# A change to a kernel

A Trainium2 kernel in raw Bass. Each change is traced through the code before it is run; then its result is given, and at the end why.

## The inputs

The reference program's inputs, by name, type and shape:

~~~text
x: float32 [4096, 256]
src: int32 [65536]
dst: int32 [65536]
edge_attr_16: float32 [65536, 16]
edge_weight: float32 [65536]
L0_gnn_vn_emb0: float32 [256]
L0_gnn_We: float32 [5, 16, 256]
L0_gnn_be: float32 [5, 256]
L0_gnn_W1: float32 [5, 256, 512]
L0_gnn_b1: float32 [5, 512]
L0_gnn_W2: float32 [5, 512, 256]
L0_gnn_b2: float32 [5, 256]
L0_gnn_bn_g: float32 [5, 256]
L0_gnn_bn_b: float32 [5, 256]
L0_gnn_bn_m: float32 [5, 256]
L0_gnn_bn_v: float32 [5, 256]
L0_gnn_Wv1: float32 [4, 256, 256]
L0_gnn_bv1: float32 [4, 256]
L0_gnn_vn_g: float32 [4, 256]
L0_gnn_vn_b: float32 [4, 256]
L0_gnn_vn_m: float32 [4, 256]
L0_gnn_vn_v: float32 [4, 256]
L0_gnn_Wv2: float32 [4, 256, 256]
L0_gnn_bv2: float32 [4, 256]
L1_gnn_W_rel: float32 [256, 256]
L1_gnn_b_rel: float32 [256]
L1_gnn_W_root: float32 [256, 256]
L1_gnn_gamma: float32 [256]
L1_gnn_beta: float32 [256]
L2_gnn_W: float32 [256, 256]
L2_gnn_att_src: float32 [8, 32]
L2_gnn_att_dst: float32 [8, 32]
L2_gnn_bias: float32 [256]
L3_gnn_W1: float32 [256, 256]
L3_gnn_b1: float32 [256]
L3_gnn_W2: float32 [256, 256]
L3_gnn_b2: float32 [256]
L3_gnn_W3: float32 [256, 256]
L3_gnn_b3: float32 [256]
~~~

## The kernel

This version passes the check below. Parts that the changes do not touch are left out, as marked.

~~~python
import numpy as np
import concourse.bass as bass
from concourse import mybir
from contextlib import ExitStack
F32 = mybir.dt.float32
I32 = mybir.dt.int32
ALU = mybir.AluOpType
ACT = mybir.ActivationFunctionType
AX = mybir.AxisListType
P = 128
N = 4096
D = 256
E = 65536
FE = 16
L = 5
DH = 2 * D
HEADS = 8
C = D // HEADS
NB = N // P
NT = E // P
U = 8
NO = NT // U
OB = 4
NG = NO // OB
RING = OB * U
MT = P // 8
GR = RING // MT
PARTS = P // FE
GW = D + HEADS
AW = D + HEADS + 1
RW = AW + 3
EPS = 1e-5
BIG = 1e38
BF16 = mybir.dt.bfloat16
PLAIN, MESSAGE, WEIGHTED = range(3)
DVE, PE = mybir.EngineType.DVE, mybir.EngineType.PE
def build(nc, x, src, dst, edge_attr, edge_weight, vn_emb0, We, be, W1, b1, W2, b2, bn_g, bn_b, bn_m, bn_v,
# ... lines 38 to 40 left out
    with ctx:
        def sb(name, shape, dt=F32):
            return ctx.enter_context(nc.sbuf_tensor(name, shape, dt))
        def pb(name, shape):
            return ctx.enter_context(nc.psum_tensor(name, shape, F32))
        def sem(name):
            return ctx.enter_context(nc.semaphore(name))
        node_table = nc.dram_tensor("node_table", [N, D], F32, kind="Internal").ap()
        att_table = nc.dram_tensor("att_table", [N, GW], F32, kind="Internal").ap()
        score_table = nc.dram_tensor("score_table", [N, HEADS], F32, kind="Internal").ap()
        stack_table = nc.dram_tensor("stack_table", [NO * P, U * P], BF16, kind="Internal").ap()
        range_scratch = nc.dram_tensor("range_scratch", [NO, 2], I32, kind="Internal").ap()
        H = sb("H", [P, NB * D])
        AGG = sb("AGG", [P, NB * AW])
        Y = sb("Y", [P, NB * D])
# ... lines 56 to 59 left out
        S = sb("S", [P, U, P])
# ... lines 61 to 111 left out
        ST = stk_f[:, U * P:3 * U * P // 2].bitcast(BF16)
# ... lines 113 to 115 left out
        cand = sb("cand", [P, U, HEADS])
        cmax = sb("cmax", [P, HEADS])
        psE = pb("psE", [P, 4 * 512])
        psA = pb("psA", [P, 512])
        psT = pb("psT", [P, 512])
        psO = pb("psO", [P, 512])
# ... lines 122 to 126 left out
        onehot_ready = sem("onehot_ready")
        onehot_used = sem("onehot_used")
        unit_added = sem("unit_added")
        stk_in = [sem(f"stk_in{n}") for n in range(OB)]
        encoded = sem("encoded")
# ... lines 132 to 163 left out
        parts_seen = sem("parts_seen")
        nd = nc.vector.alloc_register("units_dve")
        npe = nc.tensor.alloc_register("units_pe")
        na_dve, nb_dve = (nc.vector.alloc_register(f"n{c}_dve") for c in "ab")
# ... lines 168 to 171 left out
        cnt_pe = [nc.tensor.alloc_register(f"cnt{q}_pe") for q in range(2)]
        last_blk = nc.vector.alloc_register("last_block")
        def flat(ap):
            return ap.rearrange("p a b -> p (a b)")
        def copied(o, i):
            return nc.vector.tensor_scalar(o, i, 1.0, None, ALU.mult)
        def row_bcast(ap):
            return ap.partition_broadcast(P)
        def span_of(eng, h):
            v = eng.value_load(span_row[0:1, bass.ds(2 * h, 1)], min_val=NB, max_val=NB * NB + NB - 1)
            lo = nc.s_assert_within(v & (NB - 1), 0, NB - 1,
                                    skip_runtime_bounds_check_because="the low bits")
            cnt = nc.s_assert_within(v >> (NB.bit_length() - 1), 1, NB,
                                     skip_runtime_bounds_check_because="1 to NB blocks")
            return eng.snap(lo), eng.snap(cnt)
        def units(eng, lo, cnt, unit):
            unit(lo, True)
            with eng.If(cnt > 1):
                with eng.Fori(1, cnt) as j:
                    unit(nc.s_assert_within(lo + j, 0, NB - 1,
                                            skip_runtime_bounds_check_because="lo + cnt <= NB") if lo is not None
                         else None, False)
        def one_hots(dve, h, blk, c, g):
            dve.wait_ge(onehot_used, c + 4 * g + 4)
            nc.vector.scalar_tensor_tensor(
                S[:, 4 * g:4 * g + 4, :], iota[:, :].unsqueeze(1).to_broadcast([P, 4, P]),
                block_start[:, bass.ds(blk, 1)],
                dst_f[:, bass.ds(U * h + 4 * g, 4)].unsqueeze(2).to_broadcast([P, 4, P]), ALU.add, ALU.is_equal
            ).then_inc(onehot_ready, 4)
        def past_max(k):
            return isinstance(k, int) and k > L + 1
        def idx_barrier(pool, n):
            pool.wait_ge(idx_ready, n + 1)
            pool.sem_inc(idx_seen, 1)
# ... lines 206 to 218 left out
        def edge_pass(kind, k, l=0, loads=None, first_work=None):
            with nc.Block() as block:
                @block.sync
                def _(sp):
                    seen = loads(sp) if loads else None
                    if kind == MESSAGE:
                        with sp.Fori(0, NG) as i:
                            for ob in range(OB):
                                o = NO * l + OB * i + ob
                                sp.wait_ge(encoded, U * (o + 1))
                                sp.dma_start(stk[:, ob, :], stack_table[bass.ds((OB * i + ob) * P, P), :]
                                             ).then_inc(stk_in[ob], 16)
                    if seen:
                        seen(sp)
                @block.gpsimd
                def _(pool):
                    gather_rows(pool, k, node_table, D)
                @block.tensor
                def _(pe):
                    if first_work:
                        first_work[0](pe)
                    def encode(i, ob):
                        o = NO * l + OB * i + ob
                        pe.wait_ge(stk_in[ob], 16 * (NG * l + i + 1))
                        for u in range(U):
                            if u % 2 == 0:
                                pe.wait_ge(pre_added, U * o + u + 2)
                            nc.tensor.matmul(psE[:, D * u:D * u + D], stk[:, ob, P * u:P * u + P],
                                             we_stk[:, :], start=True, stop=True).then_inc(encoded, 1)
                    if kind == MESSAGE:
                        encode(0, 0)
                    with pe.Fori(0, NG) as i:
                        for ob in range(OB):
# ... lines 252 to 258 left out
                            cnt = pe.value_load(span_row[0:1, bass.ds(2 * h + 1, 1)], min_val=1, max_val=NB)
                            def unit(_, first):
                                c = pe.snap(npe)
                                pe.wait_ge(unit_added, c + 2 * U)
                                for u in range(U):
                                    q = U * ob + u
                                    if first:
                                        if kind in (MESSAGE, WEIGHTED):
                                            pe.wait_ge(message, NT * k + U * h + u + 1)
                                        else:
                                            pe.wait_ge(gathered[q], 16 * (NG * k + i + 1))
                                    if u % 4 == 0:
                                        pe.wait_ge(onehot_ready, c + u + 4)
                                    nc.tensor.matmul(psA[:, 0:D], S[:, u, :], ring[:, q, 0:D],
                                                     start=(u == 0), stop=(u == U - 1)).then_inc(onehot_used, 1)
                                pe.reg_add(npe, npe, U)
                            units(pe, None, cnt, unit)
                            pe.drain().then_inc(octet_free, 1)
                @block.scalar
# ... lines 278 to 294 left out
                def _(dve):
                    nc.vector.memset(AGG[:, :], 0.0)
                    nc.vector.memset(psA[:, 0:D], 0.0)
                    dve.reg_mov(last_blk, 0)
                    dve.drain()
                    if first_work:
                        first_work[2](dve)
                    def add_sums():
                        b = nc.s_assert_within(dve.snap(last_blk), 0, NB - 1,
                                               skip_runtime_bounds_check_because="a unit's block")
                        a = AGG[:, bass.ds(b * AW, D)]
                        return nc.vector.tensor_tensor(a, a, psA[:, 0:D], ALU.add)
                    with dve.Fori(0, NG) as i:
                        for ob in range(OB):
# ... lines 309 to 311 left out
                            def messages():
                                for u in range(U):
                                    q = U * ob + u
                                    dve.wait_ge(gathered[q], 16 * (NG * k + i + 1))
                                    if u % 2 == 0:
                                        dve.wait_ge(encoded, U * o + u + 2 + OB * U)
                                    nc.vector.tensor_tensor(ring[:, q, 0:D], ring[:, q, 0:D],
                                                            psE[:, D * u:D * u + D], ALU.add).then_inc(pre_added, 1)
                            def unit(blk, first):
                                c = dve.snap(nd)
                                if first and kind == MESSAGE:
                                    messages()
                                one_hots(dve, h, blk, c, 0)
                                dve.wait_ge(onehot_used, c + U)
                                dve.wait_ge(unit_added, c + U)
                                add_sums().then_inc(unit_added, U)
                                one_hots(dve, h, blk, c, 1)
                                dve.reg_mov(last_blk, blk)
                                dve.reg_add(nd, nd, U)
                            units(dve, lo, cnt, unit)
                    c = dve.snap(nd)
                    dve.wait_ge(onehot_used, c + U)
                    dve.wait_ge(unit_added, c + U)
                    add_sums()
        def max_pass(k):
            with nc.Block() as block:
                @block.gpsimd
                def _(pool):
                    with pool.Fori(0, NG) as i:
                        for g in range(GR):
                            r = slice(MT * g, MT * g + MT)
                            pool.wait_ge(scoresT, GR * i + g + 1)
                            nc.gpsimd.tensor_copy(idx[:, r], src_i[:, bass.ds(RING * i + MT * g, MT)]
                                                  ).then_inc(idx_ready, 1)
                            idx_barrier(pool, NO * k + GR * i + g)
                            for q in range(MT * g, MT * g + MT):
                                nc.gpsimd.indirect_dma_start(
                                    gs[:, HEADS * q:HEADS * q + HEADS], None, score_table,
                                    bass.IndirectOffsetOnAxis(ap=idx[:, q:q + 1], axis=0)).then_inc(gathered[q], 16)
                @block.tensor
                def _(pe):
                    with pe.Fori(0, NG) as i:
                        for g in range(GR):
                            n = GR * i + g
                            for q in range(MT * g, MT * g + MT):
                                pe.wait_ge(gathered[q], 16 * (NG * k + i + 1))
                            pe.wait_ge(d16_ready, n + 1)
                            nc.tensor.transpose(psE[:, 0:P], gs[:, P * g:P * g + P], ident[:, :])
                            nc.tensor.transpose(psE[:, 512:512 + P], d16[:, :], ident[:, :]).then_inc(scoresT, 1)
                            pe.wait_ge(runs_ready, n + 1)
                            nc.tensor.transpose(psE[:, 1024:1024 + P], run[:, :], ident[:, :])
                            nc.tensor.transpose(psE[:, 1536:1536 + P], last[:, :], ident[:, :]).then_inc(runsT, 1)
                            pe.wait_ge(picks_ready, n + 1)
                            for half in range(2):
                                cnt = pe.value_load(span_row[0:1, bass.ds(2 * (2 * n + half) + 1, 1)],
                                                    min_val=1, max_val=NB)
                                def unit(_, first):
                                    c = pe.snap(npe)
                                    pe.wait_ge(unit_added, c + U)
                                    for u in range(U):
                                        if u % 4 == 0:
                                            pe.wait_ge(onehot_ready, c + u + 4)
                                        nc.tensor.matmul(psA[:, (HEADS + 1) * u:(HEADS + 1) * (u + 1)], S[:, u, :],
                                                         picks[:, U * half + u, :], start=True, stop=True
                                                         ).then_inc(onehot_used, 1)
                                    pe.reg_add(npe, npe, U)
                                units(pe, None, cnt, unit)
                                pe.drain().then_inc(octet_free, 1)
                @block.vector
                def _(dve):
                    nc.vector.memset(DTp[:, 0:P], -1.0)
                    nc.vector.memset(DTp[:, 2 * P:3 * P], -2.0)
                    nc.vector.memset(GTp[:, 0:P], 0.0)
                    nc.vector.tensor_copy(a_max[:, :, :], a_src[:, :, :])
                    dve.drain()
                    uns = dve.value_load(unsorted_i[0:1, 0:1], min_val=0, max_val=1)
                    am = flat(a_max[:, :, :])
                    GT, DT = GTp[:, P:2 * P], DTp[:, P:2 * P]
                    with dve.Fori(0, 2 * NG if GR == 2 else NG) as n:
                        dve.wait_ge(scoresT, n + 2)
                        copied(d16[:, :].rearrange("p (q h) -> p q h", h=HEADS),
                               dst_f[:, bass.ds(MT * n, MT)].unsqueeze(2).to_broadcast([P, MT, HEADS])
                               ).then_inc(d16_ready, 1)
                        dve.wait_ge(scoresT, n + 3)
                        nc.vector.tensor_copy(GT, psE[:, 0:P])
                        nc.vector.tensor_copy(DT, psE[:, 512:512 + P])
                        dve.drain()
                        with dve.If(uns > 0):
                            nc.vector.tensor_copy(run[:, :], GT)
                            nc.vector.memset(last[:, :], 1.0)
                            dve.drain()
                            with dve.Fori(1, P) as s:
                                nc.vector.tensor_tensor(pen[:, :], DT, DTp[:, bass.ds(P - s, P)], ALU.is_equal)
                                dve.drain()
                                nc.vector.tensor_scalar(pen[:, :], pen[:, :], 1.0, BIG, ALU.subtract, ALU.mult)
                                dve.drain()
                                nc.vector.tensor_tensor(pen[:, :], pen[:, :], GTp[:, bass.ds(P - s, P)], ALU.add)
                                dve.drain()
                                nc.vector.tensor_tensor(run[:, :], run[:, :], pen[:, :], ALU.max)
                                dve.drain()
                                nc.vector.tensor_tensor(pen[:, :], DT, DTp[:, bass.ds(s + P, P)], ALU.not_equal)
                                dve.drain()
                                nc.vector.tensor_tensor(last[:, :], last[:, :], pen[:, :], ALU.mult)
                                dve.drain()
                        with dve.Else():
                            nc.vector.tensor_tensor(pen[:, :], DT, DTp[:, P - 1:2 * P - 1], ALU.not_equal)
                            nc.vector.tensor_tensor(last[:, :], DT, DTp[:, P + 1:2 * P + 1], ALU.not_equal)
                            dve.drain()
                            nc.vector.tensor_scalar(pen[:, :], pen[:, :], -BIG, None, ALU.mult)
                            dve.drain()
                            nc.vector.tensor_tensor_scan(run[:, :], pen[:, :], GT, -BIG, ALU.add, ALU.max)
                            dve.drain()
                        nc.vector.tensor_tensor(run[:, :], run[:, :], last[:, :], ALU.mult).then_inc(runs_ready, 1)
                        dve.wait_ge(runsT, n + 1)
                        nc.vector.tensor_copy(picks[:, :, 0:HEADS],
                                              psE[:, 1024:1024 + P].rearrange("p (q h) -> p q h", h=HEADS))
                        nc.vector.tensor_copy(picks[:, :, HEADS:HEADS + 1],
                                              psE[:, 1536:1536 + P].rearrange("p (q h) -> p q h", h=HEADS)[:, :, 0:1]
                                              ).then_inc(picks_ready, 1)
                        for half in range(2):
                            h = 2 * n + half
                            lo, cnt = span_of(dve, h)
                            def unit(blk, first):
                                c = dve.snap(nd)
                                one_hots(dve, h, blk, c, 0)
                                one_hots(dve, h, blk, c, 1)
                                dve.wait_ge(onehot_used, c + 2 * U)
                                pv = psA[:, 0:(HEADS + 1) * U].rearrange("p (u h) -> p u h", u=U)
                                nc.vector.tensor_scalar(cand[:, :, :], pv[:, :, HEADS:HEADS + 1].to_broadcast(
                                    [P, U, HEADS]), 1.0, BIG, ALU.subtract, ALU.mult)
                                dve.drain()
                                nc.vector.tensor_tensor(cand[:, :, :], cand[:, :, :], pv[:, :, 0:HEADS], ALU.add)
                                dve.drain()
                                nc.vector.tensor_reduce(cmax[:, :], cand[:, :, :].rearrange("p u h -> p h u"),
                                                        AX.X, ALU.max)
                                dve.drain()
                                a = am[:, bass.ds(blk * HEADS, HEADS)]
                                nc.vector.tensor_tensor(a, a, cmax[:, :], ALU.max)
                                dve.drain().then_inc(unit_added, U)
                                dve.reg_add(nd, nd, U)
                            units(dve, lo, cnt, unit)
        def attend_pass(k):
            W = 3 * 2 * HEADS
            found = small[:, 0:U * 2 * HEADS].rearrange("p (u h) -> p u h", u=U)
            zeros = stk_f[:, 3 * U * P // 2:2 * U * P].bitcast(BF16)[:, 0:U * W]
            turnedS = [psE[:, 512 * g:512 * g + 256].bitcast(BF16) for g in range(2)]
            def high(ap):
                return ap.bitcast(BF16).rearrange("p (e two) -> p e two", two=2)[:, :, 1:2].rearrange("p e o -> p (e o)")
            def in_range(b):
                return nc.s_assert_within(b, 0, NB - 1, skip_runtime_bounds_check_because="a block of the octet")
            def next_octet(eng, i, ob, look_up):
                if ob < OB - 1:
                    look_up(i, ob + 1)
                else:
                    with eng.If(i < NG - 1):
                        look_up(nc.s_assert_within(i + 1, 0, NG - 1,
                                                   skip_runtime_bounds_check_because="i < NG - 1"), 0)
            def one_hot(dve, q, h, b, g):
                return nc.vector.scalar_tensor_tensor(
                    S_of[q][:, 4 * g:4 * g + 4, :], iota[:, :].unsqueeze(1).to_broadcast([P, 4, P]),
                    block_start[:, bass.ds(b, 1)],
                    dst_f[:, bass.ds(U * h + 4 * g, 4)].unsqueeze(2).to_broadcast([P, 4, P]), ALU.add, ALU.is_equal)
            with nc.Block() as block:
                @block.gpsimd
                def _(pool):
                    gather_rows(pool, k, att_table, GW)
                @block.tensor
                def _(pe):
                    pe.reg_mov(na_pe, 0)
                    pe.reg_mov(nb_pe, 0)
                    pe.reg_mov(nx_pe, 0)
                    def look_up(i, ob):
                        h = OB * i + ob
                        lo, cnt = span_of(pe, h)
                        pe.reg_mov(cnt_pe[ob % 2], cnt)
                        def unit(b, first):
                            c = pe.snap(na_pe)
                            for g in range(2):
                                pe.wait_ge(a_made, c + 4 * g + 4)
                                pe.wait_ge(a_copied, c + 4 * g + 4)
                                for u in range(4 * g, 4 * g + 4):
                                    ins = nc.tensor.transpose(turnedS[g][:, P * (u % 4):P * (u % 4) + P],
                                                              high(S_of[ob][:, u, :]), ident_b[:, :])
                                ins.then_inc(a_turned, 4)
                            if first:
                                if not (isinstance(h, int) and h == 0):
                                    pe.wait_ge(logits, h)
                                nc.tensor.matmul(psO[:, 0:U * W], zeros[:, 0:P], zeros, start=True, stop=False)
                            for g in range(2):
                                pe.wait_ge(a_copied, c + U + 4 * g + 4)
                                for u in range(4 * g, 4 * g + 4):
                                    ins = nc.tensor.matmul(psO[:, W * u:W * (u + 1)], ST[:, P * u:P * u + P],
                                                           flat(tgt[:, :, :])[:, bass.ds(b * W, W)],
                                                           start=False, stop=False)
                                ins.then_inc(a_found, 4)
                            pe.reg_add(na_pe, na_pe, U)
                        units(pe, lo, cnt, unit)
                        nc.tensor.matmul(psO[:, 0:U * W], zeros[:, 0:P], zeros, start=False, stop=True).then_inc(octet_found, 1)
                    pe.wait_ge(zeros_ready, 1)
                    look_up(0, 0)
                    with pe.Fori(0, NG) as i:
                        for ob in range(OB):
                            h = OB * i + ob
                            next_octet(pe, i, ob, look_up)
                            def unit(_, first):
                                c = pe.snap(nb_pe)
                                pe.wait_ge(b_added, c + 2 * U)
                                for u in range(U):
                                    if first:
                                        pe.wait_ge(weighed, U * h + u + 1)
                                    elif u % 4 == 0:
                                        pe.wait_ge(b_made, pe.snap(nx_pe) + u + 4)
                                    nc.tensor.matmul(psA[:, 0:AW], S_of[ob][:, u, :],
                                                     ring[:, U * ob + u, 0:AW],
                                                     start=(u == 0), stop=(u == U - 1)).then_inc(b_used, 1)
                                if not first:
                                    pe.reg_add(nx_pe, nx_pe, U)
                                pe.reg_add(nb_pe, nb_pe, U)
                            units(pe, None, pe.snap(cnt_pe[ob % 2]), unit)
                            pe.drain().then_inc(octet_free, 1)
                @block.scalar
                def _(act):
                    act.reg_mov(na_act, 0)
                    def look_up(i, ob):
                        h = OB * i + ob
                        cnt = act.value_load(span_row[0:1, bass.ds(2 * h + 1, 1)], min_val=1, max_val=NB)
                        def unit(_, first):
                            c = act.snap(na_act)
                            for g in range(2):
                                act.wait_ge(a_turned, c + U + 4 * g + 4)
                                act.wait_ge(a_found, c + 4 * g + 4)
                                nc.scalar.copy(ST[:, 512 * g:512 * g + 512], turnedS[g]).then_inc(a_copied, 4)
                            act.reg_add(na_act, na_act, U)
                        units(act, None, cnt, unit)
                    look_up(0, 0)
                    with act.Fori(0, NG) as i:
# ... lines 548 to 553 left out
                def _(dve):
                    nc.vector.memset(zeros, 0.0).then_inc(zeros_ready, 1)
                    nc.vector.memset(AGG[:, :], 0.0)
                    nc.vector.memset(psA[:, 0:AW], 0.0)
                    dve.reg_mov(last_blk, 0)
                    dve.reg_mov(na_dve, 0)
                    dve.reg_mov(nb_dve, 0)
                    dve.drain()
                    def add_sums():
                        c = dve.snap(nb_dve)
                        dve.wait_ge(b_used, c + 2 * U)
                        dve.wait_ge(b_added, c + U)
                        a = AGG[:, bass.ds(in_range(dve.snap(last_blk)) * AW, AW)]
                        nc.vector.tensor_tensor(a, a, psA[:, 0:AW], ALU.add).then_inc(b_added, U)
                    def look_up(i, ob):
                        h = OB * i + ob
                        lo, cnt = span_of(dve, h)
                        dve.reg_mov(hi_dve[ob % 2], lo + cnt - 1)
                        dve.reg_mov(cnt_dve[ob % 2], cnt)
                        def unit(b, first):
                            c = dve.snap(na_dve)
                            for g in range(2):
                                if first:
                                    dve.wait_ge(b_used, dve.snap(nb_dve) + U)
                                dve.wait_ge(a_turned, c + 4 * g + 4)
                                one_hot(dve, ob, h, b, g).then_inc(a_made, 4)
                            dve.reg_add(na_dve, na_dve, U)
                        units(dve, lo, cnt, unit)
                    look_up(0, 0)
                    with dve.Fori(0, NG) as i:
                        for ob in range(OB):
# ... lines 585 to 589 left out
                            nc.vector.tensor_reduce(found, psO[:, 0:U * W].rearrange("p (u s h) -> p u h s", u=U, s=3),
                                                    AX.X, ALU.add)
                            dve.drain()
                            nc.vector.tensor_tensor(al[:, :, :], ring[:, r, D:GW], found[:, :, 0:HEADS], ALU.add)
                            dve.drain()
                            nc.vector.scalar_tensor_tensor(al[:, :, :], al[:, :, :], 0.2, al[:, :, :],
                                                           ALU.mult, ALU.max)
                            dve.drain()
                            nc.vector.tensor_tensor(al[:, :, :], al[:, :, :], found[:, :, HEADS:2 * HEADS],
                                                    ALU.subtract).then_inc(logits, 1)
                            next_octet(dve, i, ob, look_up)
                            dve.wait_ge(exps, h + 1)
                            for u in range(U):
                                q = U * ob + u
                                hv = ring[:, q, 0:D].rearrange("p (h c) -> p h c", h=HEADS)
                                nc.vector.tensor_tensor(
                                    hv, hv, ring[:, q, D:GW].unsqueeze(2).to_broadcast([P, HEADS, C]),
                                    ALU.mult).then_inc(weighed, 1)
                            add_sums()
                            hi = dve.snap(hi_dve[ob % 2])
                            dve.reg_mov(last_blk, hi)
                            dve.reg_add(nb_dve, nb_dve, U)
                            def unit(j, first):
                                if first:
                                    return
                                b = in_range(hi - j)
                                for g in range(2):
                                    dve.wait_ge(b_used, dve.snap(nb_dve) + U + 4 * g + 4)
                                    one_hot(dve, ob, h, b, g).then_inc(b_made, 4)
                                add_sums()
                                dve.reg_mov(last_blk, b)
                                dve.reg_add(nb_dve, nb_dve, U)
                            cnt = dve.snap(cnt_dve[ob % 2])
                            with dve.If(cnt > 1):
                                with dve.Fori(1, cnt) as j:
                                    unit(j, False)
                    add_sums()
        def staged(eng, *stages):
            ramp = max(2, (len(stages) + 1) // 2 * 2)
            for b in range(ramp):
                for s, stage in enumerate(stages):
# ... lines 631 to 641 left out
        def result_of(q):
            return psE[:, 512 * (2 + q):512 * (2 + q) + D]
        def node_phase(m, pre, post, hidden=False, second=False, bias=False, store=None, st=0, pool_post=None,
                       loads=None):
            def ready(b):
                return NB * m + b + 3
            def free(b):
                return NB * m + b + 1
            def rest(b, q, hb):
                pass
            with nc.Block() as block:
                @block.sync
                def _(sp):
                    if loads:
                        loads(sp)
                    def put(b, q, hb):
                        sp.wait_ge(tab_ready, NB * st + b + 1)
                        store(sp, b, q).then_inc(stored[q], 16)
                    if store:
                        staged(sp, put)
                        for q in range(2):
                            sp.wait_ge(stored[q], 16 * ((NB // 2) * (st + 1) + 1))
                        sp.sem_inc(loads_seen, 1)
                @block.gpsimd
                def _(pool):
                    def add(b, q, hb):
                        pool.wait_ge(o_used, ready(b))
                        pool.wait_ge(stored[q], 16 * ((NB // 2) * st + hb + 1))
                        pool_post(pool, b, q).then_inc(tab_ready, 1)
                    if pool_post:
                        staged(pool, add)
                @block.vector
                def _(dve):
                    def before(b, q, hb):
                        dve.wait_ge(t_done, free(b))
                        pre(dve, b, q).then_inc(t_in, 1)
                    def after(b, q, hb):
                        dve.wait_ge(o_done, ready(b))
                        if store and not pool_post:
                            dve.wait_ge(stored[q], 16 * ((NB // 2) * st + hb + 1))
                        post(dve, b, q).then_inc(o_used, 1)
                        if store and not pool_post:
                            dve.drain().then_inc(tab_ready, 1)
# ... lines 685 to 690 left out
                    def turn(b, q, hb):
                        pe.wait_ge(t_in, ready(b))
                        pe.wait_ge(t_copied, free(b))
                        for f in range(2):
                            ins = nc.tensor.transpose(turned[q][:, P * f:P * f + P],
                                                      tin[:, q, P * f:P * f + P], ident[:, :])
                        if second:
                            for f in range(2):
                                ins = nc.tensor.transpose(turned[q][:, D + P * f:D + P * f + P],
                                                          tin2[:, q, P * f:P * f + P], ident[:, :])
                        ins.then_inc(t_done, 1)
                    def hid(b, q, hb):
                        pe.wait_ge(t_copied, ready(b))
                        pe.wait_ge(hid_relu, free(b))
                        for j in range(4):
                            for f in range(2):
                                ins = nc.tensor.matmul(psE[:, 512 * q + P * j:512 * q + P * j + P],
                                                       w1_sb[:, f, P * j:P * j + P], tT[:, q, P * f:P * f + P],
                                                       start=(f == 0), stop=(f == 1))
                        ins.then_inc(hid_done, 1)
# ... lines 711 to 730 left out
                    def copy(b, q, hb):
                        act.wait_ge(t_done, ready(b))
                        act.wait_ge(hid_done if hidden else o_done, free(b))
                        ins = nc.scalar.copy(tT[:, q, :], turned[q][:, 0:D])
                        if second:
                            ins = nc.scalar.copy(tT2[:, q, :], turned[q][:, D:2 * D])
                        ins.then_inc(t_copied, 1)
                    def relu(b, q, hb):
                        act.wait_ge(hid_done, ready(b))
                        act.wait_ge(o_done, free(b))
                        for j in range(4):
                            ins = nc.scalar.activation(hT[:, q, P * j:P * j + P],
                                                       psE[:, 512 * q + P * j:512 * q + P * j + P],
                                                       ACT.Relu, bias=b1_col[:, j:j + 1])
                        ins.then_inc(hid_relu, 1)
# ... lines 746 to 749 left out
        def on_vector(steps):
            with nc.Block() as block:
                @block.vector
                def _(dve):
                    for step in steps:
                        step()
                        dve.drain()
        def on_scalar(steps):
            with nc.Block() as block:
                @block.scalar
                def _(act):
                    for step in steps:
                        step()
                        act.drain()
        def on_tensor(steps):
            with nc.Block() as block:
                @block.tensor
                def _(pe):
                    for step in steps:
                        step()
        def blk(t, b, w=D, pitch=D):
            return t[:, bass.ds(b * pitch, w)] if not isinstance(b, int) else t[:, b * pitch:b * pitch + w]
        def whole(t, w=D, pitch=D):
            return t[:, 0:NB * pitch].rearrange("p (b f) -> p b f", f=pitch)[:, :, 0:w]
        def over(row, nb=NB):
            return row.unsqueeze(1).to_broadcast([P, nb, D])
        def dma_block(*copies):
            with nc.Block() as block:
                @block.sync
                def _(sp):
                    copy_in(sp, block_copied, block_count, *copies)
        block_copied = sem("block_copied")
        block_count = [0]
        def copy_in(sp, s, count, *copies):
            for o, i in copies:
                sp.dma_start(o, i).then_inc(s, 16)
            count[0] += 16 * len(copies)
            sp.wait_ge(s, count[0])
# ... lines 788 to 798 left out
            def _(pool):
                nc.gpsimd.iota(iota_t, pattern=[[1, P]], base=0, channel_multiplier=0)
                nc.gpsimd.iota(start_t, pattern=[[P, NB]], base=0, channel_multiplier=0)
                nc.gpsimd.iota(iota_i[:, :], pattern=[[1, P]], base=0, channel_multiplier=-1)
# ... lines 803 to 818 left out
            def _(dve):
                dve.reg_mov(nd, 0)
                nc.vector.memset(ones[:, :], 1.0)
                nc.vector.memset(eps[:, :], EPS)
                nc.vector.memset(ring[:, :, AW - 1:AW], 1.0)
                nc.vector.tensor_copy(dst_f[:, :], dst_i[:, :])
# ... lines 825 to 867 left out
            def _(pool):
                nc.gpsimd.iota(iota_i[:, 0:1], pattern=[[0, 1]], base=0, channel_multiplier=1)
# ... lines 870 to 896 left out
                    def then(ins):
                        n[0] += 1
                        ins.then_inc(split_step, 1)
                        dve.wait_ge(split_step, 5 * h + n[0])
# ... lines 901 to 914 left out
            def _(pe):
                for h in range(NO):
                    pe.wait_ge(stk_made, h + 1)
                    if h >= 2:
                        pe.wait_ge(stk_copied, h - 1)
                    for u in range(U):
                        ins = nc.tensor.transpose(turned_b[h % 2][:, P * u:P * u + P], nat[:, P * u:P * u + P],
                                                  ident_b[:, :])
                    ins.then_inc(stk_turned, 1)
            @block.scalar
            def _(act):
                for h in range(NO):
                    act.wait_ge(stk_turned, h + 1)
                    if h >= 2:
                        act.wait_ge(stk_out[h % 2], 16 * (h // 2))
                    nc.scalar.copy(stk[:, h % 2, :], turned_b[h % 2]).then_inc(stk_copied, 1)
            @block.sync
            def _(sp):
                for h in range(NO):
                    sp.wait_ge(stk_copied, h + 1)
                    sp.dma_start(stack_table[P * h:P * h + P, :], stk[:, h % 2, :]).then_inc(stk_out[h % 2], 16)
                for q in range(2):
                    sp.wait_ge(stk_out[q], 16 * (NO // 2))
        def load_we(sp, l):
            for g in range(PARTS):
                sp.dma_start(we_rep[FE * g:FE * g + FE, :], at(We, l)).then_inc(we_loaded, 16)
            sp.wait_ge(we_loaded, 16 * PARTS * (l + 1))
            sp.sem_inc(loads_seen, 1)
        def at(t, l):
            return t[bass.ds(l, 1)].squeeze(0) if not isinstance(l, int) else t[l]
# ... lines 945 to 947 left out
            def _(sp):
                load_we(sp, 0)
                copy_in(sp, block_copied, block_count, (be_row[:, :], row_bcast(be[0])))
# ... lines 951 to 964 left out
        VPE, VDVE = 5, 4
        def layer(l, last_layer):
# ... lines 967 to 979 left out
            def loads(sp):
                for o, i in virtual:
                    sp.dma_start(o, i).then_inc(virtual_loaded, 16)
                for o, i in copies:
                    sp.dma_start(o, i).then_inc(layer_loaded, 16)
                def seen(sp):
                    sp.wait_ge(layer_loaded, 16 * len(copies) * (l + 1))
                    sp.sem_inc(loads_seen, 1)
                return seen
# ... lines 989 to 1008 left out
            def first_act(act):
                act.wait_ge(layer_loaded, 16 * len(copies) * (l + 1))
                ins = nc.scalar.activation(rows[:, 0, :], rows[:, 0, :], ACT.Sqrt, bias=eps[:, 0:1])
                if not last_layer:
                    act.wait_ge(virtual_loaded, 16 * len(virtual) * (l + 1))
                    ins = nc.scalar.activation(vrows[:, 0, :], vrows[:, 0, :], ACT.Sqrt, bias=eps[:, 0:1])
                ins.then_inc(roots, 1)
            def first_dve(dve):
                def chain(*steps):
                    for step in steps:
                        ins = step()
                        dve.drain()
# ... lines 1021 to 1050 left out
                chain(lambda: nc.vector.tensor_tensor(vtin, psO[:, 0:D], scale_row[:, :], ALU.mult),
                      lambda: nc.vector.tensor_tensor(vtin, vtin, vrows[:, 2, :], ALU.add))
                nc.vector.tensor_scalar(vtin, vtin, 0.0, None, ALU.max).then_inc(vn_dve, 1)
                dve.wait_ge(vn_pe, VPE * l + 4)
                nc.vector.tensor_scalar(vtT, psT[:, 0:D], 1.0, None, ALU.mult).then_inc(vn_dve, 1)
# ... lines 1056 to 1059 left out
            def pre(dve, b, q):
                return nc.vector.tensor_tensor(tin[:, q, :], blk(H, b), blk(AGG, b, D, agg_pitch), ALU.add)
            def post(dve, b, q):
                h = blk(H, b)
                if last_layer:
                    return nc.vector.tensor_tensor(blk(AGG, b, D, agg_pitch), result_of(q), h, ALU.add)
                nc.vector.scalar_tensor_tensor(h, result_of(q), 0.0, h, ALU.max, ALU.add)
                dve.drain()
                return nc.vector.tensor_tensor(h, h, vn[:, :], ALU.add)
            def table_rows(pool, b, q):
                return nc.gpsimd.tensor_tensor(tab[:, q, 0:D], blk(H, b), be_row[:, :], ALU.add)
            def store(sp, b, q):
                return sp.dma_start(node_rows(b), tab[:, q, 0:D])
# ... lines 1073 to 1078 left out
        def node_rows(b):
            return node_table[bass.ds(b * P, P), :] if not isinstance(b, int) else node_table[b * P:b * P + P, :]
# ... lines 1081 to 1087 left out
                def _(dve):
                    with dve.Fori(0, NB // 2) as j:
                        for q in range(2):
                            b = 2 * j + q
                            nc.vector.bn_stats(flat(stats[:, :, :])[:, bass.ds(b * 6, 6)],
                                               AGG[:, bass.ds(b * AW, D)])
                    dve.drain()
                    for b in range(NB):
                        nc.vector.bn_aggr(mv[:, b, :], stats[:, b, :])
# ... lines 1097 to 1100 left out
                def _(dve):
                    nc.vector.reciprocal(rstd[:, :], rstd[:, :])
                    dve.drain()
                    with dve.Fori(0, NB // 2) as j:
                        for q in range(2):
                            b = 2 * j + q
                            nc.vector.tensor_scalar(H[:, bass.ds(b * D, D)], AGG[:, bass.ds(b * AW, D)],
                                                    flat(mv[:, :, :])[:, bass.ds(b * 2, 1)],
                                                    rstd[:, bass.ds(b, 1)], ALU.subtract, ALU.mult)
# ... lines 1110 to 1114 left out
        def col_w(w):
            return w.rearrange("(f p) n -> p f n", p=P)
        def second_loads(sp):
            copy_in(sp, block_copied, block_count, (w1_sb[:, :, 0:D], col_w(W_rel)), (w1_sb[:, :, D:2 * D], col_w(W_root)),
                    (bias_row[:, :], row_bcast(b_rel)), (rows[:, 0, :], row_bcast(gamma)),
                    (rows[:, 1, :], row_bcast(beta)))
# ... lines 1121 to 1128 left out
        def pre_second(dve, b, q):
            copied(tin2[:, q, :], blk(H, b))
            dve.drain()
            return copied(tin[:, q, :], blk(AGG, b, D, AW))
        def to_agg(dve, b, q):
            return copied(blk(AGG, b, D, AW), result_of(q))
# ... lines 1135 to 1158 left out
        def pre_h(dve, b, q):
            return copied(tin[:, q, :], blk(H, b))
# ... lines 1161 to 1174 left out
        def store_att(sp, b, q):
            t = att_table[bass.ds(b * P, P), :] if not isinstance(b, int) else att_table[b * P:b * P + P, :]
            return sp.dma_start(t, tab[:, q, :])
# ... lines 1178 to 1181 left out
        both = stk_f[:, 8 * P:8 * P + NB * 2 * HEADS].rearrange("p (b h) -> p b h", b=NB)
# ... lines 1183 to 1217 left out
        def dv(b):
            return dinv[:, bass.ds(b, 1)] if not isinstance(b, int) else dinv[:, b:b + 1]
        def pre_conv(dve, b, q):
            nc.vector.tensor_tensor(tin2[:, q, :], blk(AGG, b, D, AW), blk(Y, b), ALU.add)
            dve.drain()
            nc.vector.scalar_tensor_tensor(tin2[:, q, :], tin2[:, q, :], dv(b), rows[:, 0, :], ALU.mult, ALU.add)
            dve.drain()
            return nc.vector.tensor_scalar(tin[:, q, :], tin2[:, q, :], 0.0, None, ALU.max)
        def post_conv(dve, b, q):
            nc.vector.tensor_scalar(tab[:, q, 0:D], result_of(q), dv(b), None, ALU.mult)
            return nc.vector.tensor_scalar(blk(Y, b), result_of(q), dv(b), None, ALU.mult)
        def store_conv(sp, b, q):
            return sp.dma_start(node_rows(b), tab[:, q, 0:D])
# ... lines 1231 to 1243 left out
_INS = ["x", "src", "dst", "edge_attr_16", "edge_weight", "L0_gnn_vn_emb0", "L0_gnn_We", "L0_gnn_be", "L0_gnn_W1",
# ... lines 1245 to 1249 left out
def kernel(**inputs):
# ... lines 1251 to 1254 left out
    for name in _INS:
        a = np.ascontiguousarray(inputs[name])
        arrays[f"in_{name}"] = a
        args.append(nc.dram_tensor(f"in_{name}", a.shape, mybir.dt.from_np(a.dtype), kind="ExternalInput").ap())
    args.append(nc.dram_tensor("out_dram", [N, D], F32, kind="ExternalOutput").ap())
# ... lines 1260 to 1263 left out
~~~

## The check

Each version is built for the chip and then run in the instruction-level simulator with its race detector on. The run must end, and the outputs must be finite and agree with the reference within bounds. A version can fail by a data race, a semaphore race, a deadlock, NaN or inf, wrong values, a read of memory that it has not written, or a refusal by the build. The simulator fills memory that was never written with NaN and refuses most reads of bytes that still belong to an earlier tile.

## Change 1, to the kernel above

~~~diff
--- before.py
+++ after.py
@@ -367,7 +367,7 @@
                                                     min_val=1, max_val=NB)
                                 def unit(_, first):
                                     c = pe.snap(npe)
-                                    pe.wait_ge(unit_added, c + U)
+                                    pe.wait_ge(unit_added, c + 2 * U)
                                     for u in range(U):
                                         if u % 4 == 0:
                                             pe.wait_ge(onehot_ready, c + u + 4)
@@ -382,11 +382,30 @@
                     nc.vector.memset(DTp[:, 0:P], -1.0)
                     nc.vector.memset(DTp[:, 2 * P:3 * P], -2.0)
                     nc.vector.memset(GTp[:, 0:P], 0.0)
+                    nc.vector.memset(psA[:, 0:(HEADS + 1) * U], 0.0)
+                    dve.reg_mov(last_blk, 0)
                     nc.vector.tensor_copy(a_max[:, :, :], a_src[:, :, :])
                     dve.drain()
                     uns = dve.value_load(unsorted_i[0:1, 0:1], min_val=0, max_val=1)
                     am = flat(a_max[:, :, :])
                     GT, DT = GTp[:, P:2 * P], DTp[:, P:2 * P]
+                    def merge_last(c):
+                        dve.wait_ge(onehot_used, c + U)
+                        pv = psA[:, 0:(HEADS + 1) * U].rearrange("p (u h) -> p u h", u=U)
+                        nc.vector.tensor_scalar(cand[:, :, :], pv[:, :, HEADS:HEADS + 1].to_broadcast(
+                            [P, U, HEADS]), 1.0, BIG, ALU.subtract, ALU.mult)
+                        dve.drain()
+                        nc.vector.tensor_tensor(cand[:, :, :], cand[:, :, :], pv[:, :, 0:HEADS], ALU.add
+                                                ).then_inc(unit_added, U)
+                        dve.drain()
+                        nc.vector.tensor_reduce(cmax[:, :], cand[:, :, :].rearrange("p u h -> p h u"),
+                                                AX.X, ALU.max)
+                        dve.drain()
+                        a = am[:, bass.ds(nc.s_assert_within(
+                            dve.snap(last_blk), 0, NB - 1,
+                            skip_runtime_bounds_check_because="a unit's block") * HEADS, HEADS)]
+                        nc.vector.tensor_tensor(a, a, cmax[:, :], ALU.max)
+                        dve.drain()
                     with dve.Fori(0, 2 * NG if GR == 2 else NG) as n:
                         dve.wait_ge(scoresT, n + 2)
                         copied(d16[:, :].rearrange("p (q h) -> p q h", h=HEADS),
@@ -423,6 +442,7 @@
                             dve.drain()
                         nc.vector.tensor_tensor(run[:, :], run[:, :], last[:, :], ALU.mult).then_inc(runs_ready, 1)
                         dve.wait_ge(runsT, n + 1)
+                        dve.wait_ge(onehot_used, dve.snap(nd) + U)
                         nc.vector.tensor_copy(picks[:, :, 0:HEADS],
                                               psE[:, 1024:1024 + P].rearrange("p (q h) -> p q h", h=HEADS))
                         nc.vector.tensor_copy(picks[:, :, HEADS:HEADS + 1],
@@ -434,22 +454,12 @@
                             def unit(blk, first):
                                 c = dve.snap(nd)
                                 one_hots(dve, h, blk, c, 0)
+                                merge_last(c)
                                 one_hots(dve, h, blk, c, 1)
-                                dve.wait_ge(onehot_used, c + 2 * U)
-                                pv = psA[:, 0:(HEADS + 1) * U].rearrange("p (u h) -> p u h", u=U)
-                                nc.vector.tensor_scalar(cand[:, :, :], pv[:, :, HEADS:HEADS + 1].to_broadcast(
-                                    [P, U, HEADS]), 1.0, BIG, ALU.subtract, ALU.mult)
-                                dve.drain()
-                                nc.vector.tensor_tensor(cand[:, :, :], cand[:, :, :], pv[:, :, 0:HEADS], ALU.add)
-                                dve.drain()
-                                nc.vector.tensor_reduce(cmax[:, :], cand[:, :, :].rearrange("p u h -> p h u"),
-                                                        AX.X, ALU.max)
-                                dve.drain()
-                                a = am[:, bass.ds(blk * HEADS, HEADS)]
-                                nc.vector.tensor_tensor(a, a, cmax[:, :], ALU.max)
-                                dve.drain().then_inc(unit_added, U)
+                                dve.reg_mov(last_blk, blk)
                                 dve.reg_add(nd, nd, U)
                             units(dve, lo, cnt, unit)
+                    merge_last(dve.snap(nd))
         def attend_pass(k):
             W = 3 * 2 * HEADS
             found = small[:, 0:U * 2 * HEADS].rearrange("p (u h) -> p u h", u=U)
~~~

### Trace

1. The diff, in order.
- PE unit in `max_pass`: `wait_ge(unit_added, c + U)` becomes `c + 2 * U`.
- DVE preamble: new memset of `psA[:, 0:(HEADS + 1) * U]` (72 fp32 columns, one bank) and `reg_mov(last_blk, 0)`.
- New `merge_last(c)`: waits on `onehot_used`, reads `psA`, writes `cand`, `cmax` and `a_max`, increments `unit_added` by U.
- New wait `onehot_used >= nd + U` before the `picks` copies.
- The DVE unit becomes one-hots g=0, `merge_last(c)`, one-hots g=1, `reg_mov(last_blk, blk)`. The merge of the unit's own sums and the wait `onehot_used >= c + 2 * U` go.
- One `merge_last(dve.snap(nd))` is added after the loop.

2. Starting values. The initial increments are in lines left out, but the passing code fixes the offsets. In `edge_pass` the DVE waits for `onehot_used >= c + U` before the `add_sums` whose increment PE awaits ahead of any matmul of the unit, so `onehot_used` leads by U = 8. In `edge_pass` the DVE waits `unit_added >= c + U` before its first increment, so `unit_added` also leads by 8. With c = nd at a pass's start, both stand at c + 8. The pass-end `add_sums()` of `edge_pass` has no `then_inc`, so every edge pass ends with `unit_added = nd + 8`. The old `max_pass` added 8 per unit and also ended at nd + 8. The only printed reset of nd is the setup `dve.reg_mov(nd, 0)`.

3. First unit of the new max pass, counting from c = 0. One-hots g=0 wait for 4, and `onehot_used` is 8. `onehot_ready` rises by 4. PE waits `unit_added >= 16`, which is at 8, so it holds. `merge_last(0)` waits `onehot_used >= 8`, which is met, and reads the zeroed `psA`: `cand` = (0 - 1) * 1e38 + 0 = -1e38. That leaves `a_max` of block 0 unchanged under a max. The `tensor_tensor` that reads `pv` last increments `unit_added` to 16 on completion. PE then writes `psA`. The 72 columns are all written before, by the memset, and each later unit writes all eight 9-column groups.

4. A middle unit, c = 80. Is there a `psA` overlap between DVE reads and PE writes? `merge_last` waits `onehot_used >= 88`, meaning every matmul of the unit before. PE waits `unit_added >= 96`. It stood at 88 and reaches 96 only when the second `psA` read completes; the first read was drained ahead of it. The order closes in both directions, and the Trainium skill's rule that PSUM be guarded by bank is kept.

5. `S` inside the pass. Slices 0 to 3 are rewritten after `onehot_used >= c + 4`, and slices 4 to 7 after `c + 8`. With the g=1 one-hots behind the merge, PE can run u = 0 to 3 and then holds at `onehot_ready >= c + 8`, which the DVE still supplies. No cycle.

6. `picks` across octet pairs. The last unit of step n can still be in matmuls when the DVE goes to n + 1, since the wait for c + 2U is gone. The new `dve.wait_ge(onehot_used, dve.snap(nd) + U)` covers all its matmuls before `picks` is overwritten. At n = 0 it asks for nd + 8, which is already there. PE needs only `picks_ready` after that, and `runsT` precedes, so there is no circular wait.

7. `psE`, `gs`, `d16`, `run`, `last`: PE issues the transposes for n + 1 after its matmuls of n, and the DVE's waits on `scoresT` and `runsT` stand unchanged. `psE` and `psA` are separate tensors in separate banks. `cand` and `cmax` are drained between uses on the DVE. The index `last_blk` is 0 at first, then each unit's block, so `a_max` gets the right column group. The operands are the same ones the DVE used before.

8. Last unit and the tail. After the loop with final count T = nd, the in-loop merges have brought `unit_added` to T + 8. The tail `merge_last(T)` waits `onehot_used >= T + 8`, meaning all matmuls, and merges the last sums correctly. Its `tensor_tensor` carries `.then_inc(unit_added, U)` too, so the pass ends at T + 16. There is one merge per unit plus one, while the registers advance once per unit. The value agrees with nothing in step 2, and no printed line takes the 8 back.

9. Who uses `unit_added` next? `attend_pass` uses `b_added`, `b_used` and its own registers. Does an edge pass follow? `past_max(k)` returns `k > L + 1`, a test for passes numbered after the max pass. The `AW` column set to 1.0 in `ring` (`memset(ring[:, :, AW - 1:AW], 1.0)`) is summed only in `attend_pass`, with its `AGG` row of width AW. The `dv(b)` scale and `pre_conv`, `post_conv`, `store_conv` write `node_table`, which `edge_pass` gathers through `gather_rows(pool, k, node_table, D)`, and `pre_conv` reads `AGG` sums. If, as its name suggests, `dinv` comes from those counts, the convolution passes come after attention and run through `edge_pass`. The call lines themselves are left out.

10. First unit of such a pass, c = T. PE: `pe.wait_ge(unit_added, c + 2 * U)` asks for T + 16, which is already met. It next waits for the gather and for `onehot_ready >= c + 4`. DVE: one-hots g=0 complete and raise `onehot_ready`; then it waits `onehot_used >= T + 8` and `unit_added >= T + 8`, both met, and issues `add_sums()` reading `psA[:, 0:D]`. PE may start `matmul(psA[:, 0:D], ..., start=(u == 0))` at the same moment. Nothing orders the read and the write.

11. A middle unit, c = T + 80. The DVE reads `psA` for the previous unit after `onehot_used >= c + 8`. PE's wait for c + 16 is met by the surplus before this `add_sums` has begun. The matmuls u = 0 to 3 need only the first half of the one-hots, which the DVE finishes just ahead of `add_sums`. So the overlap is the usual schedule, in every unit. The skill's PSUM page says that a TensorE write and a VectorE read in one bank and quadrant at once is a collision error, not arbitrated. If PE wins, `start=True` also overwrites the previous block's sums, so values would be lost as well.

12. Could the surplus be a semaphore race or a hang instead? All `unit_added` increments during the passes printed here come from the DVE in its own order, and waits are met early rather than never. That rules out a deadlock and makes the memory access the thing that is unordered.

13. Forecast. Inside `max_pass` the deferred merge holds on every line. The tail merge leaves `unit_added` U too high, and the next `edge_pass` loses its PE wait on `add_sums`. The unordered `psA` write against the DVE read comes first; wrong sums would only follow from it. The remaining doubt is the unprinted order of passes.

Verdict before the run: it fails with a data race (chance of passing: 6 in 100).

### Result

The version failed with a data race.

~~~text
PsumBankConflict: PSUM bank conflict (core 0): PE WRITE(psA) and the earlier DVE READ(psA) both use PSUM bank 4, partitions 0-31, and nothing orders them: the earlier instruction is DVE instruction #8203 and engine PE is only synchronized with DVE instructions through #8202.
Prior Instruction I-13143 : DVE TensorTensor out=[dt.float32@AGG_set:R[DVE_tmp_13148][[8480, 128], [1, 256]]] in=[dt.float32@AGG_set:R[DVE_tmp_13148][[8480, 128], [1, 256]], dt.float32@psA_set:[[512, 128], [1, 256]]] op=AluOpType.add  update:S[unit_added]+=8
Current Instruction I-12799 :  PE Matmult wait:S[onehot_ready]>=R[PE_tmp_12796] out=[dt.float32@psA_set:[[512, 128], [1, 256]]] in=[dt.float32@ring_set:[[8576, 128], [1, 256]], dt.float32@S_set:[[1024, 128], [1, 128]]] start_tensor_calc=True stop_tensor_calc=False tile_size=(128, 128) tile_position=(0, 0)  update:S[onehot_used]++1
~~~

## Trying a fix

Step 8 names the surplus of U and steps 10 and 11 the overlap: PE's `Matmult` into `psA`, bank 4, is not ordered after DVE #8203, the read by `add_sums` that carries `unit_added` += 8. The repair is a tail merge without an increment.

~~~diff
--- before.py
+++ after.py
@@ -390,5 +390,5 @@
                     am = flat(a_max[:, :, :])
                     GT, DT = GTp[:, P:2 * P], DTp[:, P:2 * P]
-                    def merge_last(c):
+                    def merge_last(c, more=True):
                         dve.wait_ge(onehot_used, c + U)
                         pv = psA[:, 0:(HEADS + 1) * U].rearrange("p (u h) -> p u h", u=U)
@@ -396,6 +396,7 @@
                             [P, U, HEADS]), 1.0, BIG, ALU.subtract, ALU.mult)
                         dve.drain()
-                        nc.vector.tensor_tensor(cand[:, :, :], cand[:, :, :], pv[:, :, 0:HEADS], ALU.add
-                                                ).then_inc(unit_added, U)
+                        ins = nc.vector.tensor_tensor(cand[:, :, :], cand[:, :, :], pv[:, :, 0:HEADS], ALU.add)
+                        if more:
+                            ins.then_inc(unit_added, U)
                         dve.drain()
                         nc.vector.tensor_reduce(cmax[:, :], cand[:, :, :].rearrange("p u h -> p h u"),
@@ -460,5 +461,5 @@
                                 dve.reg_add(nd, nd, U)
                             units(dve, lo, cnt, unit)
-                    merge_last(dve.snap(nd))
+                    merge_last(dve.snap(nd), False)
         def attend_pass(k):
             W = 3 * 2 * HEADS
~~~

The max pass now ends with `unit_added` at nd + 8, so the next `edge_pass` waits for c + 16 until its own `add_sums` has completed. The tail merge still waits for all matmuls, and no unit of the pass follows it that would need its increment; `edge_pass` ends the same way. The remaining risk is a fault in attention or later code that the race hid, which the counts do not suggest. Chance of passing: 93 in 100.

The patched version passed the check.

The pass confirms that dropping the tail increment orders the matmuls into `psA` after `add_sums` again; the patched version was not run on a chip. The patch cures the fault: the semaphore again rises once per unit. It adds no wait and gives up nothing of the deferred merge. The printed tail of `edge_pass` already has no increment, so no other printed place needs mending.

## Why change 1 failed

The rule is that a pass must leave `unit_added` at `nd` + U, because the next pass counts its waits from `nd`. It comes from the waits in `edge_pass`. Before the change `max_pass` raised the semaphore once per unit and kept that lead.

A chip run would be at risk too: the Trainium skill's PSUM page states that a TensorE write and a VectorE read of one bank and quadrant at once raise an error and give wrong reads (not run).

The trace in hindsight. The right cause was reached. Step 8 decided it, and its counts hold; steps 10 and 11 follow it to the pair in the message.

Step 9 has false words: "`pre_conv`, `post_conv`, `store_conv` write `node_table`". Only `store_conv` does; `pre_conv` writes `tin2` and `tin`, and `post_conv` writes `tab` and `Y`. This does not touch the finding.

The start value of 8 in step 2 is inferred from printed waits, since the initial increments are left out. Step 9 guessed that an `edge_pass` follows the max pass. The message bears it out: the 256-column add into `AGG` is that of `edge_pass`, and a pass before the max pass has no surplus. The pass of the patched version, which only takes the tail increment away, agrees with both. Which unit collided is not shown.

To carry over. When a merge is deferred by one unit and a tail call is added after the loop, count the shared semaphore at the end of the pass against the unit counter, because a later pass using the same pair inherits any surplus as a lost wait.
